# Destination of the element-wise result in the row-maximum pass of a two-layer graph attention kernel in raw Bass

A Trainium2 kernel in raw Bass, reviewed for correctness before it was run.

## The reference

~~~python
import numpy as np
import jax
import jax.numpy as jnp
def _softmax(x, axis=-1):
    return jax.nn.softmax(x, axis=axis)
def _gelu(x):
    return jax.nn.gelu(x, approximate=True)
def _silu(x):
    return jax.nn.silu(x)
def _sigmoid(x):
    return jax.nn.sigmoid(x)
def _layernorm(x, axis=-1, eps=1e-05):
    m = jnp.mean(x, axis=axis, keepdims=True)
    v = jnp.var(x, axis=axis, keepdims=True)
    return (x - m) / jnp.sqrt(v + eps)
def _scatter_add(tgt, idx, src, axis=0):
    return tgt.at[idx].add(src)
def _segment_sum(src, seg, n):
    return jax.ops.segment_sum(src, seg, n)
kernel_name = 'mk_adj_resnorm_d2_adj_r2_afcbfd'
def setup_inputs(seed: int=0):
    np.random.seed(seed)
    _w = jnp.asarray
    def _rec_inputs():
        import jax
        import jax.numpy as jnp
        _gk = jax.random.key(seed)
        x = -0.0002928 + 1 * jax.random.normal(jax.random.fold_in(_gk, 1), (8, 1024, 128), jnp.float32)
        _a = jax.random.bernoulli(jax.random.fold_in(_gk, 2), 0.0078125, (8, 1024, 1024))
        _a = jnp.logical_or(_a, jnp.swapaxes(_a, -1, -2))
        _a = jnp.logical_or(_a, jnp.eye(1024, dtype=bool))
        adj = _a.astype(jnp.int32)
        return (x, adj)
    x, adj = _rec_inputs()
    def _L0_gnn_setup():
        import jax, jax.numpy as jnp
        import numpy as np
        UNITS = 128
        NUM_HEADS = 8
        HEAD_DIM = UNITS // NUM_HEADS
        B, N = (8, 1024)
        key = jax.random.key(seed)
        ks = jax.random.split(key, 7)
        node_features = jax.random.normal(ks[0], (B, N, UNITS), dtype=jnp.float32)
        adjacency_matrix = jax.random.randint(ks[1], (B, N, N), 0, 2, dtype=jnp.int32)
        s = 1.0 / np.sqrt(UNITS)
        Wq = jax.random.normal(ks[2], (UNITS, UNITS), dtype=jnp.float32) * s
        Wk = jax.random.normal(ks[3], (UNITS, UNITS), dtype=jnp.float32) * s
        Wv = jax.random.normal(ks[4], (UNITS, UNITS), dtype=jnp.float32) * s
        Wo = jax.random.normal(ks[5], (UNITS, UNITS), dtype=jnp.float32) * s
        bo = jnp.zeros((UNITS,), dtype=jnp.float32)
        return {'node_features': node_features, 'adjacency_matrix': adjacency_matrix, 'Wq': Wq, 'Wk': Wk, 'Wv': Wv, 'Wo': Wo, 'bo': bo}
    _L0_gnn_all = _L0_gnn_setup()
    _L0_gnn_in = {k: v for k, v in _L0_gnn_all.items() if k in ('Wq', 'Wk', 'Wv', 'Wo', 'bo')}
    del _L0_gnn_all
    def _L1_gnn_setup():
        import jax, jax.numpy as jnp
        import numpy as np
        B, S, DIN, DOUT = (8, 1024, 128, 128)
        ALPHA = 0.2
        NEG = -9000000000000000.0
        key = jax.random.key(seed)
        k1, k2, k3, k4 = jax.random.split(key, 4)
        x = jax.random.normal(k1, (B, S, DIN), dtype=jnp.float32)
        adj = jax.random.randint(k2, (B, S, S), 0, 2, dtype=jnp.int32)
        limW = float(np.sqrt(6.0 / (DIN + DOUT)))
        lima = float(np.sqrt(6.0 / (2 * DOUT + 1)))
        W = jax.random.uniform(k3, (DOUT, DIN), jnp.float32, -limW, limW)
        a = jax.random.uniform(k4, (1, 2 * DOUT), jnp.float32, -lima, lima)
        return {'x': x, 'adj': adj, 'W': W, 'a': a}
    _L1_gnn_all = _L1_gnn_setup()
    _L1_gnn_in = {k: v for k, v in _L1_gnn_all.items() if k in ('W', 'a')}
    del _L1_gnn_all
    return {'x': x, 'adj': adj, 'L0_gnn_Wq': _L0_gnn_in['Wq'], 'L0_gnn_Wk': _L0_gnn_in['Wk'], 'L0_gnn_Wv': _L0_gnn_in['Wv'], 'L0_gnn_Wo': _L0_gnn_in['Wo'], 'L0_gnn_bo': _L0_gnn_in['bo'], 'L1_gnn_W': _L1_gnn_in['W'], 'L1_gnn_a': _L1_gnn_in['a']}
def reference(x, adj, L0_gnn_Wq, L0_gnn_Wk, L0_gnn_Wv, L0_gnn_Wo, L0_gnn_bo, L1_gnn_W, L1_gnn_a):
    import jax
    import jax.numpy as jnp
    def _L0_gnn_ref(node_features, adjacency_matrix, Wq, Wk, Wv, Wo, bo):
        import jax, jax.numpy as jnp
        import numpy as np
        UNITS = 128
        NUM_HEADS = 8
        HEAD_DIM = UNITS // NUM_HEADS
        B, N = (8, 1024)
        b, n, _ = node_features.shape
        h, d = (NUM_HEADS, HEAD_DIM)
        q = (node_features @ Wq).reshape(b, n, h, d).transpose(0, 2, 1, 3)
        k = (node_features @ Wk).reshape(b, n, h, d).transpose(0, 2, 1, 3)
        v = (node_features @ Wv).reshape(b, n, h, d).transpose(0, 2, 1, 3)
        scores = jnp.einsum('bhqd,bhkd->bhqk', q, k) / jnp.sqrt(jnp.float32(d))
        mask = adjacency_matrix[:, None, :, :] > 0
        scores = jnp.where(mask, scores, jnp.float32(-1000000000.0))
        w = jax.nn.softmax(scores, axis=-1)
        ctx = jnp.einsum('bhqk,bhkd->bhqd', w, v)
        ctx = ctx.transpose(0, 2, 1, 3).reshape(b, n, h * d)
        return ctx @ Wo + bo
    def _L1_gnn_ref(x, adj, W, a):
        import jax, jax.numpy as jnp
        import numpy as np
        B, S, DIN, DOUT = (8, 1024, 128, 128)
        ALPHA = 0.2
        NEG = -9000000000000000.0
        h = jnp.einsum('bsf,of->bso', x, W)
        a1 = a[0, :DOUT]
        a2 = a[0, DOUT:]
        f_i = h @ a1
        f_j = h @ a2
        e = f_i[:, :, None] + f_j[:, None, :]
        e = jnp.where(e >= 0, e, ALPHA * e)
        att = jnp.where(adj > 0, e, NEG)
        att = jax.nn.softmax(att, axis=2)
        h_prime = jnp.einsum('bij,bjo->bio', att, h)
        return h_prime
    x = _layernorm(x + _L0_gnn_ref(x, adj, L0_gnn_Wq, L0_gnn_Wk, L0_gnn_Wv, L0_gnn_Wo, L0_gnn_bo), axis=-1)
    x = _layernorm(x + _L1_gnn_ref(x, adj, L1_gnn_W, L1_gnn_a), axis=-1)
    return x
_drawn_inputs = setup_inputs
def setup_inputs(seed=0):
    import zlib
    import numpy as np
    out = dict(_drawn_inputs(seed))
    spreads = {'L0_gnn_bo': (0.0, 0.1)}
    factors = {}
    for name, (base, spread) in spreads.items():
        noise = np.random.default_rng([zlib.crc32(name.encode()), seed]).standard_normal(out[name].shape)
        drawn = base * np.exp(spread * noise) if base else spread * noise
        out[name] = jnp.asarray(drawn.astype(out[name].dtype))
    for name, factor in factors.items():
        out[name] = (out[name] * factor).astype(out[name].dtype)
    return out
~~~

## The kernel before

This version failed with a data race:

~~~text
RaceCondition: Single-core race (core 0)
WRITE(junk) without proper synchronization with prior op WRITE(junk) which is DVE instruction #23, but this WRITE is only synchronized with DVE instructions through #21.
Prior Instruction I-1880 : DVE TENSOR_TENSOR_REDUCE_ADD_MAX out=[dt.bfloat16@junk_set:[[1024, 128], [1, 1024]], dt.float32@rowmax_set:[[64, 128], [1, 1]]] in=[dt.float32@slot1_set:[[1024, 128], [1, 1024]], dt.bfloat16@biasN_set:[[8192, 128], [1, 1024]], -300000000000000000000000000000000000000, 1] isa_opcode=174 verify=True op_name=TENSOR_TENSOR_REDUCE_ADD_MAX rd1_en=True subdim=0 shape=CustomDveShape.TTSS imm2=0.0 row=1 perf_max=0 stateful=False 
Current Instruction I-1885 : DVE TENSOR_TENSOR_REDUCE_ADD_MAX out=[dt.bfloat16@junk_set:[[1024, 128], [1, 1024]], dt.float32@rowmax_set+1:[[64, 128], [1, 1]]] in=[dt.float32@slot2_set:[[1024, 128], [1, 1024]], dt.bfloat16@biasN_set+1024:[[8192, 128], [1, 1024]], -300000000000000000000000000000000000000, 1] isa_opcode=174 verify=True op_name=TENSOR_TENSOR_REDUCE_ADD_MAX rd1_en=True subdim=0 shape=CustomDveShape.TTSS imm2=0.0 row=1 perf_max=0 stateful=False 
~~~

~~~python
from contextlib import ExitStack
import concourse.bass as bass
from concourse import mybir
ALU = mybir.AluOpType
ACT = mybir.ActivationFunctionType
F32 = mybir.dt.float32
BF16 = mybir.dt.bfloat16
I32 = mybir.dt.int32
AX_X = mybir.AxisListType.X
BIG = 1.0e9
FLOOR = -1.0e8
EPS = 1e-5
ALPHA = 0.2
KPART = (0, 0, 1, 1, 0, 2)
QPART = (0, 1, 0, 1, 2, 0)
BLOCKS = len(KPART)
def build(nc, x, xT, adj, adjT, Wq, Wk, Wv, Wo, bo, W, a, out):
    B, N, D = x.shape
    H = 8
    HD = D // H
    T = N // 128
    HALF = N // 2
    CH = T // 2
    HG = 4
    NG = H // HG
    SCALE = 1.0 / float(HD) ** 0.5
    KROWS = BLOCKS * HD
    SROWS = KROWS + 3
    HW = D + 3
    VW = 32
    with ExitStack() as ctx:
        def sb(name, shape, dt):
            return ctx.enter_context(nc.sbuf_tensor(name, shape, dt))
        def sem(name):
            return ctx.enter_context(nc.semaphore(name))
        slots = [ctx.enter_context(nc.psum_tensor(f"slot{i}", [128, N], F32)) for i in range(3)]
        acc = ctx.enter_context(nc.psum_tensor("acc", [128, N], F32))
        ident = sb("ident", [128, 128], F32)
        identb = sb("identb", [128, 128], BF16)
        ones = sb("ones", [128, 128], F32)
        negones = sb("negones", [128, 128], F32)
        wq = sb("wq", [D, D], F32)
        wk = sb("wk", [D, D], F32)
        wv = sb("wv", [D, D], F32)
        wo = sb("wo", [D, D], F32)
        w_of = sb("w_of", [D, D], F32)
        acol = sb("acol", [D, 2], F32)
        a1wide = sb("a1wide", [D, D], F32)
        wh = sb("wh", [D, D + 2], F32)
        u1wide = sb("u1wide", [D, 2, D], F32)
        bo_all = sb("bo_all", [128, D], F32)
        exponent = sb("exponent", [128, T], F32)
        carrier = sb("carrier", [128, H * T + 2], F32)
        xT_sb = sb("xT_sb", [D, N], F32)
        x_sb = sb("x_sb", [128, T, D], F32)
        xb = sb("xb", [128, T, D], F32)
        raw = [sb(f"raw{i}", [128, 2, N], I32) for i in range(2)]
        biasT = sb("biasT", [128, T, N], BF16)
        biasN = sb("biasN", [128, T, N], BF16)
        rest = sb("rest", [128, N], F32)
        parts = [[sb(f"{n}part{i}", [128, N], BF16) for i in range(3)] for n in "qk"]
        qst = sb("qst", [SROWS, H, N], BF16)
        kst = sb("kst", [SROWS, H, N], BF16)
        vst = sb("vst", [128, T, H, VW], F32)
        vsum = sb("vsum", [128, H, VW], F32)
        junk = sb("junk", [128, N], BF16)
        rowmax = sb("rowmax", [128, H * T], F32)
        negmax = sb("negmax", [128, H * T], F32)
        negrest = sb("negrest", [H * T, 128], F32)
        negparts = [sb(f"negpart{i}", [H * T, 128], BF16) for i in range(3)]
        weights = sb("weights", [128, T, N], F32)
        ctxT = sb("ctxT", [128, NG, N], F32)
        ctxn = sb("ctxn", [128, T, D], F32)
        fix = sb("fix", [128, 4, H, HD], F32)
        den = sb("den", [128, T, H], F32)
        empty = sb("empty", [128, T, H], F32)
        rden = sb("rden", [128, T, H], F32)
        ctxnT = sb("ctxnT", [D, N], F32)
        y = sb("y", [128, T, D], F32)
        x1 = sb("x1", [128, T, D], F32)
        x1T = sb("x1T", [D, N], F32)
        stats = sb("stats", [128, T, 6], F32)
        meanvar = sb("meanvar", [128, T, 2], F32)
        vareps = sb("vareps", [128, T], F32)
        rstd = sb("rstd", [128, T], F32)
        hst = sb("hst", [128, T, HW], F32)
        hsum = sb("hsum", [128, HW], F32)
        running = sb("running", [128, N], F32)
        nbmax = sb("nbmax", [128, T], F32)
        shift = sb("shift", [128, T], F32)
        diag = sb("diag", [128, T, 128], F32)
        row1 = rest
        row2 = sb("row2", [128, N], F32)
        scratch = nc.dram_tensor("parts_scratch", [2, 3, H, HD, N], BF16, kind="Internal").ap()
        negscratch = nc.dram_tensor("neg_scratch", [3, H * T, 128], BF16, kind="Internal").ap()
        jobs = ["q", "k", "v", "vsum"]
        jobs += [("max", h, t) for h in range(H) for t in range(T)]
        jobs += ["negmax"]
        jobs += [("unit", g, t, i) for g in range(NG) for t in range(T) for i in range(HG)]
        jobs += ["ctx0", "ctx1", "ctxT", "wo", "x1T", "h0", "h1", "hsum", "runT", "row1", "row2",
                 "out0", "out1"]
        slot_of = {j: n % 3 for n, j in enumerate(jobs)}
        use_of = {j: n // 3 for n, j in enumerate(jobs)}
        uses = [sum(1 for j in jobs if slot_of[j] == s) for s in range(3)]
        slot_full = [sem(f"slot{i}_full") for i in range(3)]
        slot_free = [sem(f"slot{i}_free") for i in range(3)]
        def take(eng, b, job):
            s, k = slot_of[job], use_of[job]
            eng.wait_ge(slot_free[s], b * uses[s] + k)
            return slots[s]
        def filled(ins, job):
            ins.then_inc(slot_full[slot_of[job]], 1)
        def read(eng, b, job):
            s, k = slot_of[job], use_of[job]
            eng.wait_ge(slot_full[s], b * uses[s] + k + 1)
            return slots[s]
        def release(ins, job):
            ins.then_inc(slot_free[slot_of[job]], 1)
        def released(eng, b, job):
            s, k = slot_of[job], use_of[job]
            eng.wait_ge(slot_free[s], b * uses[s] + k + 1)
        def alone(eng, at):
            eng.memset(carrier[:, at:at + 1], 0.0)
        consts_in = sem("consts_in")
        bo_in = sem("bo_in")
        consts_made = sem("consts_made")
        setup_mm = sem("setup_mm")
        setup_copied = sem("setup_copied")
        x_in = sem("x_in")
        raw_in = [sem(f"raw{i}_in") for i in range(2)]
        masks_made = sem("masks_made")
        part0_made = sem("part0_made")
        parts_made = sem("parts_made")
        parts_out = sem("parts_out")
        stacks_in = sem("stacks_in")
        vsum_made = sem("vsum_made")
        negparts_made = sem("negparts_made")
        negparts_out = sem("negparts_out")
        negmax_made = sem("negmax_made")
        units_used = sem("units_used")
        acc_full = sem("acc_full")
        acc_read = sem("acc_read")
        ctxn_made = sem("ctxn_made")
        xb_made = sem("xb_made")
        vareps_made = sem("vareps_made")
        rstd_made = sem("rstd_made")
        x1_made = sem("x1_made")
        running_made = sem("running_made")
        diag_made = sem("diag_made")
        logits_made = sem("logits_made")
        logits_masked = sem("logits_masked")
        weights_made = sem("weights_made")
        y_out = sem("y_out")
        out_done = sem("out_done")
        dve_step = sem("dve_step")
        pool_step = sem("pool_step")
        DVE_STEPS = 46
        SETUP_STEPS = 1
        block = ctx.enter_context(nc.Block())
        bo_row = bo.rearrange("(o d) -> o d", o=1)
        @block.sync
        def _(sp):
            for dst, src in ((wq, Wq), (wk, Wk), (wv, Wv), (wo, Wo), (w_of, W),
                             (acol, a.rearrange("o (c d) -> d (o c)", c=2))):
                with nc.allow_non_contiguous_dma(reason="a is 256 numbers"):
                    sp.dma_start(dst[:], src).then_inc(consts_in, 16)
            sp.dma_start(bo_all[:], bo_row.to_broadcast([128, D])).then_inc(bo_in, 16)
            with sp.Fori(0, B) as b:
                sp.wait_ge(slot_full[slot_of["v"]], b * uses[slot_of["v"]])
                sp.wait_ge(xb_made, b)
                sp.dma_start(xT_sb[:], xT[b]).then_inc(x_in, 16)
                sp.dma_start(x_sb[:], x[b].rearrange("(t p) d -> p t d", p=128)).then_inc(x_in, 16)
                for c in range(2 * CH):
                    src = (adjT if c < CH else adj)[b].rearrange("(t p) n -> p t n", p=128)
                    t0 = 2 * (c % CH)
                    if c >= 2:
                        sp.wait_ge(masks_made, b * 2 * CH + c - 1)
                    else:
                        sp.wait_ge(masks_made, b * 2 * CH)
                    sp.dma_start(raw[c % 2][:], src[:, t0:t0 + 2, :]).then_inc(raw_in[c % 2], 16)
                for s in range(2):
                    sp.wait_ge(parts_made, 2 * b + s + 1)
                    for i in range(3):
                        sp.dma_start(scratch[s, i].rearrange("h d n -> (h d) n"),
                                     parts[s][i][:]).then_inc(parts_out, 16)
                sp.wait_ge(parts_out, b * 96 + 96)
                sp.wait_ge(units_used, b * H * T)
                for r in range(BLOCKS):
                    rows = slice(r * HD, (r + 1) * HD)
                    sp.dma_start(qst[rows], scratch[0, QPART[r]].rearrange("h d n -> d h n")).then_inc(stacks_in, 16)
                    sp.dma_start(kst[rows], scratch[1, KPART[r]].rearrange("h d n -> d h n")).then_inc(stacks_in, 16)
                sp.wait_ge(negparts_made, b + 1)
                for i in range(3):
                    sp.dma_start(negscratch[i], negparts[i][:]).then_inc(negparts_out, 16)
                sp.wait_ge(negparts_out, b * 48 + 48)
                sp.dma_start(qst[KROWS:SROWS],
                             negscratch.rearrange("i (h t) n -> i h (t n)", h=H)).then_inc(negmax_made, 16)
                sp.wait_ge(y_out, b + 1)
                sp.dma_start(out[b].rearrange("(t p) d -> p t d", p=128), y[:]).then_inc(out_done, 16)
            sp.wait_ge(out_done, 16 * B)
        @block.tensor
        def _(pe):
            kw = dict(start=True, stop=True)
            pe.wait_ge(consts_in, 96)
            pe.wait_ge(consts_made, 2)
            pe.transpose(slots[0][:, 0:D], w_of[:], ident[:])
            pe.matmul(slots[0][:, D:D + 2], w_of[:], acol[:], **kw)
            pe.matmul(slots[0][:, 256:256 + D], w_of[:], a1wide[:], **kw).then_inc(setup_mm, 1)
            pe.wait_ge(setup_copied, 1)
            with pe.Fori(0, B) as b:
                pe.wait_ge(x_in, b * 32 + 32)
                for job, w in (("q", wq), ("k", wk)):
                    ps = take(pe, b, job)
                    for c in range(2):
                        cols = slice(c * HALF, (c + 1) * HALF)
                        mm = pe.matmul(ps[:, cols], w[:], xT_sb[:, cols], **kw)
                    filled(mm, job)
                ps = take(pe, b, "v")
                for t in range(T):
                    mm = pe.matmul(ps[:, t * 128:(t + 1) * 128], xT_sb[:, t * 128:(t + 1) * 128], wv[:], **kw)
                filled(mm, "v")
                ps = take(pe, b, "vsum")
                released(pe, b, "v")
                for t in range(T):
                    mm = pe.matmul(ps[:, 0:H * VW], ones[:], vst[:, t].rearrange("p h d -> p (h d)"),
                                   start=(t == 0), stop=(t == T - 1))
                filled(mm, "vsum")
                pe.wait_ge(stacks_in, b * 32 * BLOCKS + 32 * BLOCKS)
                for h in range(H):
                    for t in range(T):
                        ps = take(pe, b, ("max", h, t))
                        for c in range(2):
                            cols = slice(c * HALF, (c + 1) * HALF)
                            mm = pe.matmul(ps[:, cols], qst[0:KROWS, h, t * 128:(t + 1) * 128],
                                           kst[0:KROWS, h, cols], **kw)
                        filled(mm, ("max", h, t))
                ps = take(pe, b, "negmax")
                pe.wait_ge(dve_step, SETUP_STEPS + b * DVE_STEPS + NEG_STEP)
                filled(pe.matmul(ps[0:H * T, 0:128], negmax[:], ident[:], **kw), "negmax")
                pe.wait_ge(negmax_made, b * 16 + 16)
                pe.wait_ge(masks_made, (b + 1) * 2 * CH)
                def scores(g, t, i):
                    h = g * HG + i
                    job = ("unit", g, t, i)
                    ps = take(pe, b, job)
                    for c in range(2):
                        cols = slice(c * HALF, (c + 1) * HALF)
                        pe.matmul(ps[:, cols], identb[:], biasT[:, t, cols], start=True, stop=False)
                        mm = pe.matmul(ps[:, cols], kst[:, h, t * 128:(t + 1) * 128], qst[:, h, cols],
                                       start=False, stop=True)
                    filled(mm, job)
                def context(g, t):
                    quad = g * T + t
                    for i in range(HG):
                        released(pe, b, ("unit", g, t, i))
                    if t == 0:
                        pe.wait_ge(acc_read, b * NG + g)
                    for c in range(2):
                        cols = slice(c * HALF, (c + 1) * HALF)
                        for i in range(HG):
                            mm = pe.matmul(acc[VW * i:VW * (i + 1), cols], vst[:, t, g * HG + i],
                                           weights[:, (HG * quad + i) % 8, cols],
                                           start=(t == 0), stop=(t == T - 1))
                    mm.then_inc(units_used, HG)
                quads = [(g, t) for g in range(NG) for t in range(T)]
                for n, (g, t) in enumerate(quads):
                    for i in range(HG):
                        scores(g, t, i)
                    if n:
                        context(*quads[n - 1])
                context(*quads[-1])
                for k in range(2):
                    job = f"ctx{k}"
                    ps = take(pe, b, job)
                    pe.wait_ge(acc_read, b * NG + NG)
                    for t in range(4):
                        for g in range(NG):
                            mm = pe.transpose(ps[:, (t * NG + g) * 128:(t * NG + g + 1) * 128],
                                              ctxT[:, g, (4 * k + t) * 128:(4 * k + t + 1) * 128], ident[:])
                    filled(mm, job)
                ps = take(pe, b, "ctxT")
                pe.wait_ge(ctxn_made, 2 * b + 2)
                for t in range(T):
                    mm = pe.transpose(ps[:, t * 128:(t + 1) * 128], ctxn[:, t], ident[:])
                filled(mm, "ctxT")
                ps = take(pe, b, "wo")
                released(pe, b, "ctxT")
                for t in range(T):
                    mm = pe.matmul(ps[:, t * 128:(t + 1) * 128], ctxnT[:, t * 128:(t + 1) * 128], wo[:], **kw)
                filled(mm, "wo")
                ps = take(pe, b, "x1T")
                pe.wait_ge(x1_made, b + 1)
                for t in range(T):
                    mm = pe.transpose(ps[:, t * 128:(t + 1) * 128], x1[:, t], ident[:])
                filled(mm, "x1T")
                released(pe, b, "x1T")
                for k in range(2):
                    job = f"h{k}"
                    ps = take(pe, b, job)
                    for t in range(4):
                        mm = pe.matmul(ps[:, t * 256:t * 256 + D + 2],
                                       x1T[:, (4 * k + t) * 128:(4 * k + t + 1) * 128], wh[:], **kw)
                    filled(mm, job)
                ps = take(pe, b, "hsum")
                for k in range(2):
                    released(pe, b, f"h{k}")
                for t in range(T):
                    mm = pe.matmul(ps[:, 0:HW], ones[:], hst[:, t], start=(t == 0), stop=(t == T - 1))
                filled(mm, "hsum")
                ps = take(pe, b, "runT")
                pe.wait_ge(running_made, b + 1)
                for t in range(T):
                    mm = pe.transpose(ps[:, t * 128:(t + 1) * 128], running[:, t * 128:(t + 1) * 128], ident[:])
                filled(mm, "runT")
                for k in range(2):
                    job = f"row{k + 1}"
                    ps = take(pe, b, job)
                    pe.wait_ge(diag_made, b + 1)
                    for c in range(2):
                        cols = slice(c * HALF, (c + 1) * HALF)
                        pe.matmul(ps[:, cols], u1wide[:, k], x1T[:, cols], start=True, stop=False)
                        mm = pe.matmul(ps[:, cols], negones[:],
                                       diag[:, 4 * c:4 * c + 4].rearrange("p t n -> p (t n)"),
                                       start=False, stop=True)
                    filled(mm, job)
                for k in range(2):
                    job = f"out{k}"
                    ps = take(pe, b, job)
                    pe.wait_ge(weights_made, b * T + T)
                    for t in range(4):
                        for j in range(T):
                            mm = pe.matmul(ps[:, t * 256:t * 256 + HW],
                                           weights[:, j, (4 * k + t) * 128:(4 * k + t + 1) * 128],
                                           hst[:, j], start=(j == 0), stop=(j == T - 1))
                    filled(mm, job)
        @block.scalar
        def _(act):
            act.wait_ge(setup_mm, 1)
            act.activation(wh[:], slots[0][:, 0:D + 2], ACT.Copy)
            act.activation(u1wide[:, 1], slots[0][:, 256:256 + D], ACT.Copy, scale=ALPHA)
            act.activation(u1wide[:, 0], slots[0][:, 256:256 + D], ACT.Copy).then_inc(setup_copied, 1)
            with act.Fori(0, B) as b:
                for s, job in enumerate("qk"):
                    ps = read(act, b, job)
                    act.wait_ge(parts_out, b * 96)
                    act.activation(parts[s][0][:], ps[:], ACT.Copy).then_inc(part0_made, 1)
                ps = read(act, b, "vsum")
                act.wait_ge(ctxn_made, 2 * b)
                ins = act.activation(vsum[:].rearrange("p h d -> p (h d)"), ps[:, 0:H * VW], ACT.Copy)
                release(ins, "vsum")
                n = 0
                for g in range(NG):
                    for t in range(T):
                        for i in range(HG):
                            ps = read(act, b, ("unit", g, t, i))
                            if n >= 8:
                                act.wait_ge(units_used, b * H * T + n - 7 + (-(n - 7)) % HG)
                            else:
                                act.wait_ge(units_used, b * H * T)
                                if n == 0:
                                    act.wait_ge(y_out, b)
                            ins = act.activation(weights[:, n % 8], ps[:], ACT.Exp, scale=SCALE)
                            release(ins, ("unit", g, t, i))
                            n += 1
                ps = read(act, b, "ctxT")
                release(act.activation(ctxnT[:], ps[:], ACT.Copy), "ctxT")
                ps = read(act, b, "x1T")
                release(act.activation(x1T[:], ps[:], ACT.Copy), "x1T")
                for k in range(2):
                    ps = read(act, b, f"h{k}")
                    view = ps[:].rearrange("p (t w) -> p t w", w=256)[:, :, 0:D + 2]
                    ins = act.activation(hst[:, 4 * k:4 * k + 4, 0:D + 2], view, ACT.Copy)
                    release(ins, f"h{k}")
                ps = read(act, b, "hsum")
                release(act.activation(hsum[:], ps[:, 0:HW], ACT.Copy), "hsum")
                for k, row in enumerate((row1, row2)):
                    ps = read(act, b, f"row{k + 1}")
                    release(act.activation(row[:], ps[:], ACT.Copy), f"row{k + 1}")
                for t in range(T):
                    act.wait_ge(logits_masked, b * T + t + 1)
                    act.activation(weights[:, t], weights[:, t], ACT.Exp).then_inc(weights_made, 1)
        @block.gpsimd
        def _(pool):
            pool.memset(ones[:], 1.0)
            pool.memset(negones[:], -1.0)
            pool.memset(exponent[:], -0.5).then_inc(pool_step, 1)
            pool.wait_ge(pool_step, 1)
            pool.affine_select(out=ident[:], in_=ones[:], compare_op=ALU.is_equal, fill=0.0, base=0,
                               pattern=[[-1, 128]], channel_multiplier=1).then_inc(pool_step, 1)
            pool.wait_ge(pool_step, 2)
            pool.tensor_copy(identb[:], ident[:]).then_inc(consts_made, 1)
            pool.wait_ge(bo_in, 16)
            with pool.Fori(0, B) as b:
                pool.wait_ge(x_in, b * 32 + 32)
                pool.wait_ge(x1_made, b)
                pool.tensor_tensor(xb[:], x_sb[:], bo_all[:].unsqueeze(1).to_broadcast([128, T, D]),
                                   ALU.add).then_inc(xb_made, 1)
                pool.wait_ge(vareps_made, 2 * b + 1)
                pool.tensor_tensor(rstd[:], vareps[:], exponent[:], ALU.pow).then_inc(rstd_made, 1)
                for t in range(T):
                    pool.wait_ge(logits_made, b * T + t + 1)
                    pool.tensor_tensor(weights[:, t], weights[:, t], biasT[:, t],
                                       ALU.add).then_inc(logits_masked, 1)
                pool.wait_ge(vareps_made, 2 * b + 2)
                pool.tensor_tensor(rstd[:], vareps[:], exponent[:], ALU.pow).then_inc(rstd_made, 1)
        @block.vector
        def _(dve):
            steps = [0]
            base = [0]
            def link(ins):
                steps[0] += 1
                ins.then_inc(dve_step, 1)
                dve.wait_ge(dve_step, base[0] + steps[0])
            dve.wait_ge(consts_in, 96)
            dve.memset(kst[KROWS:SROWS], 1.0)
            dve.memset(hst[:, :, D + 2:HW], 1.0)
            link(dve.memset(vst[:, :, :, HD:VW], 0.0))
            dve.memset(vst[:, :, :, HD:HD + 1], 1.0)
            dve.tensor_copy(a1wide[:], acol[:, 0:1].to_broadcast([D, D])).then_inc(consts_made, 1)
            assert steps[0] == SETUP_STEPS
            def layernorm(b, k, src, dst):
                for t in range(T):
                    ins = dve.bn_stats(stats[:, t], src[:, t])
                link(ins)
                alone(dve, H * T + k)
                for t in range(T):
                    ins = dve.bn_aggr(meanvar[:, t], stats[:, t])
                link(ins)
                dve.tensor_scalar(vareps[:], meanvar[:, :, 1], EPS, None, ALU.add).then_inc(vareps_made, 1)
                dve.wait_ge(rstd_made, 2 * b + k + 1)
                for t in range(T):
                    ins = dve.tensor_scalar(dst[:, t], src[:, t], meanvar[:, t, 0:1], rstd[:, t:t + 1],
                                            ALU.subtract, ALU.mult)
                return ins
            with dve.Fori(0, B) as b:
                base[0] = SETUP_STEPS + b * DVE_STEPS
                steps[0] = 0
                for c in range(2 * CH):
                    dve.wait_ge(raw_in[c % 2], (b * CH + c // 2 + 1) * 16)
                    if c == 0:
                        dve.wait_ge(logits_masked, b * T)
                    t0 = 2 * (c % CH)
                    dst = (biasT if c < CH else biasN)[:, t0:t0 + 2, :]
                    dve.tensor_scalar(dst, raw[c % 2][:], 0, -BIG, ALU.is_le, ALU.mult).then_inc(masks_made, 1)
                for s, job in enumerate("qk"):
                    ps = read(dve, b, job)
                    dve.wait_ge(part0_made, 2 * b + s + 1)
                    ins = dve.tensor_tensor(rest[:], ps[:], parts[s][0][:], ALU.subtract)
                    release(ins, job)
                    released(dve, b, job)
                    link(dve.tensor_copy(parts[s][1][:], rest[:]))
                    ins = dve.tensor_tensor(parts[s][2][:], rest[:], parts[s][1][:], ALU.subtract)
                    ins.then_inc(parts_made, 1)
                    dve.wait_ge(parts_made, 2 * b + s + 1)
                ps = read(dve, b, "v")
                ins = dve.tensor_copy(vst[:, :, :, 0:HD], ps[:].rearrange("p (t h d) -> p t h d", t=T, h=H))
                release(ins, "v")
                for h in range(H):
                    for t in range(T):
                        ps = read(dve, b, ("max", h, t))
                        if h == 0 and t == 0:
                            link(dve.memset(rowmax[:], 0.0))
                        alone(dve, h * T + t)
                        ins = dve.tensor_tensor_reduce(junk[:], ps[:], biasN[:, t], 1.0, -3.0e38, ALU.add,
                                                       ALU.max, rowmax[:, h * T + t:h * T + t + 1])
                        release(ins, ("max", h, t))
                for t in range(T - 3, T):
                    released(dve, b, ("max", H - 1, t))
                link(dve.tensor_scalar(negmax[:], rowmax[:], FLOOR, -1.0, ALU.max, ALU.mult))
                assert steps[0] == NEG_STEP, ("neg", steps[0])
                ps = read(dve, b, "negmax")
                neg = ps[0:H * T, 0:128]
                dve.wait_ge(negparts_out, b * 48)
                link(dve.tensor_copy(negparts[0][:], neg))
                ins = dve.tensor_tensor(negrest[:], neg, negparts[0][:], ALU.subtract)
                release(ins, "negmax")
                released(dve, b, "negmax")
                link(dve.tensor_copy(negparts[1][:], negrest[:]))
                dve.tensor_tensor(negparts[2][:], negrest[:], negparts[1][:], ALU.subtract).then_inc(negparts_made, 1)
                for g in range(NG):
                    dve.wait_ge(units_used, b * H * T + (g + 1) * HG * T)
                    dve.tensor_copy(ctxT[:, g], acc[:]).then_inc(acc_read, 1)
                for k in range(2):
                    ps = read(dve, b, f"ctx{k}")
                    view = ps[:].rearrange("p (t h d) -> p t h d", t=4, h=H)
                    tt = slice(4 * k, 4 * k + 4)
                    link(dve.tensor_scalar(empty[:, tt], view[:, :, :, HD], 0.0, None, ALU.is_equal))
                    link(dve.scalar_tensor_tensor(out=den[:, tt], in0=empty[:, tt], scalar=float(N),
                                                  in1=view[:, :, :, HD], op0=ALU.mult, op1=ALU.add))
                    link(dve.reciprocal(rden[:, tt], den[:, tt]))
                    released(dve, b, "vsum")
                    link(dve.tensor_tensor(fix[:], empty[:, tt].unsqueeze(3).to_broadcast([128, 4, H, HD]),
                                           vsum[:, :, 0:HD].unsqueeze(1).to_broadcast([128, 4, H, HD]), ALU.mult))
                    ins = dve.tensor_tensor(fix[:], view[:, :, :, 0:HD], fix[:], ALU.add)
                    release(ins, f"ctx{k}")
                    released(dve, b, f"ctx{k}")
                    ins = dve.tensor_tensor(ctxn[:, tt].rearrange("p t (h d) -> p t h d", h=H), fix[:],
                                            rden[:, tt].unsqueeze(3).to_broadcast([128, 4, H, HD]), ALU.mult)
                    ins.then_inc(ctxn_made, 1)
                ps = read(dve, b, "wo")
                dve.wait_ge(xb_made, b + 1)
                dve.wait_ge(out_done, b * 16)
                ins = dve.tensor_tensor(y[:].rearrange("p t d -> p (t d)"), ps[:],
                                        xb[:].rearrange("p t d -> p (t d)"), ALU.add)
                release(ins, "wo")
                released(dve, b, "wo")
                ins = layernorm(b, 0, y, x1)
                ins.then_inc(x1_made, 1)
                for k in range(2):
                    released(dve, b, f"h{k}")
                link(dve.tensor_scalar(running[:], biasT[:, 0], hst[:, 0, D + 1:D + 2], None, ALU.add))
                for t in range(1, T):
                    ins = dve.scalar_tensor_tensor(out=running[:], in0=biasT[:, t], scalar=hst[:, t, D + 1:D + 2],
                                                   in1=running[:], op0=ALU.add, op1=ALU.max)
                    if t < T - 1:
                        link(ins)
                ins.then_inc(running_made, 1)
                ps = read(dve, b, "runT")
                ins = dve.tensor_reduce(nbmax[:], ps[:].rearrange("p (t n) -> p t n", t=T), AX_X, ALU.max)
                release(ins, "runT")
                released(dve, b, "runT")
                link(dve.tensor_tensor(nbmax[:], nbmax[:], hst[:, :, D], ALU.add))
                link(dve.scalar_tensor_tensor(out=shift[:], in0=nbmax[:], scalar=ALPHA, in1=nbmax[:],
                                              op0=ALU.mult, op1=ALU.max))
                dve.tensor_tensor(diag[:], ident[:].unsqueeze(1).to_broadcast([128, T, 128]),
                                  shift[:].unsqueeze(2).to_broadcast([128, T, 128]), ALU.mult).then_inc(diag_made, 1)
                link(dve.tensor_scalar(rden[:, :, 0], hst[:, :, D + 1], ALPHA, None, ALU.mult))
                for k in range(2):
                    released(dve, b, f"row{k + 1}")
                dve.wait_ge(units_used, (b + 1) * H * T)
                for t in range(T):
                    link(dve.tensor_scalar(weights[:, t], row1[:], hst[:, t, D + 1:D + 2], None, ALU.add))
                    ins = dve.scalar_tensor_tensor(out=weights[:, t], in0=row2[:], scalar=rden[:, t, 0:1],
                                                   in1=weights[:, t], op0=ALU.add, op1=ALU.max)
                    ins.then_inc(logits_made, 1)
                released(dve, b, "hsum")
                for k in range(2):
                    ps = read(dve, b, f"out{k}")
                    view = ps[:].rearrange("p (t w) -> p t w", w=256)
                    tt = slice(4 * k, 4 * k + 4)
                    dcol = view[:, :, D + 2]
                    link(dve.tensor_scalar(empty[:, tt, 0], dcol, 0.0, None, ALU.is_equal))
                    link(dve.scalar_tensor_tensor(out=den[:, tt, 0], in0=empty[:, tt, 0], scalar=float(N),
                                                  in1=dcol, op0=ALU.mult, op1=ALU.add))
                    link(dve.reciprocal(den[:, tt, 1], den[:, tt, 0]))
                    link(dve.tensor_tensor(empty[:, tt, 1], empty[:, tt, 0], den[:, tt, 1], ALU.mult))
                    for t in range(4):
                        u = 4 * k + t
                        ins = dve.scalar_tensor_tensor(out=y[:, u], in0=view[:, t, 0:D], scalar=den[:, u, 1:2],
                                                       in1=x1[:, u], op0=ALU.mult, op1=ALU.add)
                    release(ins, f"out{k}")
                    released(dve, b, f"out{k}")
                    for t in range(4):
                        u = 4 * k + t
                        ins = dve.scalar_tensor_tensor(out=y[:, u], in0=hsum[:, 0:D], scalar=empty[:, u, 1:2],
                                                       in1=y[:, u], op0=ALU.mult, op1=ALU.add)
                    link(ins)
                layernorm(b, 1, y, y).then_inc(y_out, 1)
                assert steps[0] == DVE_STEPS, steps[0]
NEG_STEP = 4
_OUT = (8, 1024, 128)
def kernel(x, adj, L0_gnn_Wq, L0_gnn_Wk, L0_gnn_Wv, L0_gnn_Wo, L0_gnn_bo, L1_gnn_W, L1_gnn_a):
    import numpy as np
    import concourse.bacc as bacc
    from concourse.bass_utils import run_bass_kernel_spmd
    x, adj = np.asarray(x), np.asarray(adj)
    ins = {
        "x": x, "xT": np.ascontiguousarray(x.transpose(0, 2, 1)),
        "adj": adj, "adjT": np.ascontiguousarray(adj.transpose(0, 2, 1)),
        "Wq": np.asarray(L0_gnn_Wq), "Wk": np.asarray(L0_gnn_Wk), "Wv": np.asarray(L0_gnn_Wv),
        "Wo": np.asarray(L0_gnn_Wo), "bo": np.asarray(L0_gnn_bo), "W": np.asarray(L1_gnn_W),
        "a": np.asarray(L1_gnn_a),
    }
    nc = bacc.Bacc("TRN2", target_bir_lowering=False, num_devices=1)
    arrays, args = {}, []
    for name, v in ins.items():
        arrays[f"in_{name}"] = v
        args.append(nc.dram_tensor(f"in_{name}", v.shape, mybir.dt.from_np(v.dtype), kind="ExternalInput").ap())
    args.append(nc.dram_tensor("out_0", _OUT, F32, kind="ExternalOutput").ap())
    build(nc, *args)
    r = run_bass_kernel_spmd(nc, [arrays], core_ids=[0])
    return r.results[0]["out_0"]
~~~

## The change

The kernel runs masked multi-head attention and a GAT layer, each followed by a residual and a layer norm, over eight graphs with hand-placed semaphores. The row-maximum pass adds the mask bias to each score tile with `tensor_tensor_reduce` and keeps only the accumulator column in `rowmax`. The element-wise result is not needed, so the shared `junk` scratch is dropped and the sum goes back into the PSUM slot it was read from. The slot handshake that already guards the tile then also orders these throw-away writes.

~~~diff
--- before.py
+++ after.py
@@ -62,9 +62,8 @@
         qst = sb("qst", [SROWS, H, N], BF16)
         kst = sb("kst", [SROWS, H, N], BF16)
         vst = sb("vst", [128, T, H, VW], F32)
         vsum = sb("vsum", [128, H, VW], F32)
-        junk = sb("junk", [128, N], BF16)
         rowmax = sb("rowmax", [128, H * T], F32)
         negmax = sb("negmax", [128, H * T], F32)
         negrest = sb("negrest", [H * T, 128], F32)
         negparts = [sb(f"negpart{i}", [H * T, 128], BF16) for i in range(3)]
@@ -460,9 +459,9 @@
                         ps = read(dve, b, ("max", h, t))
                         if h == 0 and t == 0:
                             link(dve.memset(rowmax[:], 0.0))
                         alone(dve, h * T + t)
-                        ins = dve.tensor_tensor_reduce(junk[:], ps[:], biasN[:, t], 1.0, -3.0e38, ALU.add,
+                        ins = dve.tensor_tensor_reduce(ps[:], ps[:], biasN[:, t], 1.0, -3.0e38, ALU.add,
                                                        ALU.max, rowmax[:, h * T + t:h * T + t + 1])
                         release(ins, ("max", h, t))
                 for t in range(T - 3, T):
                     released(dve, b, ("max", H - 1, t))
~~~

## The check

The check is the build for the chip, then a run in the instruction-level simulator with its race detector on. The run must end, and the outputs must be finite and agree with the reference within bounds. The ways it can end:

A. it passes
B. a data race: two accesses to the same memory (SBUF, PSUM or DRAM) that nothing orders, a PSUM bank conflict among them
C. a semaphore race: a wait that different increments can meet, or an increment or clear that is not ordered with a wait and can change what the wait sees
D. deadlock or hang: instructions wait on each other for ever, whether the build finds the cycle, the simulator stops, or the run times out
E. NaN or inf turns up in an output or on the way
F. wrong values: finite, but they differ from the reference by more than the check allows
G. a read of memory that was never written or still holds another tile's data, or an access out of bounds
H. the build refuses the kernel: no space, an operand or instruction that the hardware rules do not allow, or a check of the builder such as low-precision accumulation
I. the chip stops the program with an error

## The review, before the run

**The changed write.** The old race was DVE #23 against a later DVE write of `junk`, with DVE ordered only through #21. Each write now lands in `slots[s]`.
- Jobs (0,0), (0,1) and (0,2) use slots 1, 2 and 0, so neighbouring writes touch different tensors.
- The next write to slot 1 is job (0,3). Its `read` waits for a PE fill. That fill waited on `slot_free[1]`, which `release(ins, ("max", h, t))` raises from the earlier reduce.
- The chain DVE → PE → DVE therefore orders write after write. The old run already relied on such chains: PE refilled slot 1 after ACT's read of "k", ordered only through DVE.

**Other outputs of the same instruction.** `rowmax` columns are distinct, and the memset before them is linked. `alone` already wrote neighbouring `carrier` columns with no wait between that covers the earlier one, and the old run did not flag them, so strided columns are told apart. The three `released` waits before `negmax` cover the last reduce.

**Legality.** The output is now fp32 in PSUM. The PSUM page of the Trainium skill allows VectorE four-byte writes there and at most one PSUM tensor input; `biasN` is in SBUF. Input and output patterns are identical, so the in-place access is element by element. Three slots and `acc` at two banks each make eight banks.

**PSUM state.** Every later fill starts with `start=True`, so DVE leftovers are overwritten. Context groups use separate quadrants (`VW * i`) and banks.

**Slot counts.** There are 4+64+1+64+13 = 146 jobs, giving uses of 49, 49 and 48. Every job is filled once and released once: q, k, v, max, negmax, ctx, wo, runT and out by DVE, the rest by ACT.

**Step count.** 2 + 1 + 1 + 2 + 8 + 2 + 7 + 2 + 1 + 8 + 10 + 2 = 46, matching `DVE_STEPS`; `NEG_STEP` is 4.

**Unit pipeline.** Unit 8 needs `units_used` at 4, which comes from context(0,0), issued before scores(0,2). Unit 12 needs 8, from context(0,1), issued before scores(0,3). There is no cycle. Each b adds 16 × 4 = 64 = H·T. `acc_read` guards `acc` between groups.

**Later code, beyond where the old run stopped.**
- `negparts` and `negrest`: linked or `released`; the DMA waits on `negparts_made`, and reuse waits on `negparts_out`.
- `fix`, `den`, `empty`, `rden`: every dependent pair has a link or a `released` between.
- `rstd` and `vareps`: Pool and DVE alternate through `vareps_made` and `rstd_made`.
- - `running`: each in-place maximum but the last is linked; PE waits on `running_made`.
- `weights`: DVE waits on all `units_used`; then `logits_made`, `logits_masked`, `weights_made`; the next batch waits on `y_out`.
- `row1` aliases `rest`: ACT's write follows DVE's split, and the next split follows DVE's own linked reads.
- `y`: rewritten only after `out_done`.
- `biasT`: the next batch waits on `logits_masked`; PE's reads finished earlier.
- `qst`, `kst`: SP waits for the previous batch's `units_used`; scratch reads finished before PE's `stacks_in` wait passed.

**DMA semaphores.** Waits are on full totals (32, 96, 192, 48). `raw_in` has one transfer in flight per semaphore.

**Uninitialised reads.** The `vst` padding, the ones rows of `kst` and the last column of `hst` are set. PSUM views read only filled columns: 130 of 256 for h, 131 for out.

**Numerics.** Three-part bf16 splits with six products keep near-fp32 scores. `negmax` is added from the same product, so exponents stay near or below zero. Self loops mean no row is empty. The second layer's shift is the leaky maximum over neighbours. The layouts of `negscratch`, ctx, `diag` and out check by index.

**Space.** SBUF use falls by 2 KiB.

**Least trust.** The `tensor_tensor_reduce(ps[:], ps[:], ...)` line: a custom DVE instruction whose output has moved to PSUM, in place. Next is the long unexecuted tail.

Chances: A 0.79, B 0.07, C 0.02, D 0.02, E 0.01, F 0.03, G 0.01, H 0.04, I 0.01.

Forecast: A.

## The result

The version passed the check.

## Why

**What the earlier race was.** Five DVE instructions come before the loop. In the first trip eight mask ops, three ops each for q and k, and the `vst` copy bring the count to 20. The linked `memset(rowmax[:], 0.0)` is #21, the `alone` memset is #22 and the first reduce is #23. This matches the report: #23 writes `junk`, while the next reduce "is only synchronized with DVE instructions through #21". No wait on DVE covered #23, because `release` only raises a semaphore and DVE did not wait on it before the next `junk` write.

**Why the new destination has no such pair.** Jobs (0,0), (0,1) and (0,2) stand at positions 4, 5 and 6 of `jobs`, so `n % 3` gives slots 1, 2 and 0. Neighbouring reduces therefore write different PSUM tensors. Slot 1 is next written by job (0,3).
- PE refills it only after `eng.wait_ge(slot_free[s], b * uses[s] + k)`, which needs the release attached to reduce (0,0).
- DVE enters reduce (0,3) only after `read` sees that refill.

The path DVE → PE → DVE orders the two writes without a new semaphore. A destination fixed to one slot would have broken this, since it would write a slot that PE may be filling or that still holds unread scores.

**Leftover sums in PSUM.** No later reader takes them. Each later fill opens its columns with `start=True`, or is a transpose. An accumulating matmul without that first flag could have added onto the leftovers.

**Legality.** `ps` is fp32, and the only other tensor input, `biasN`, is in SBUF. The PSUM page of the Trainium skill asks for four-byte VectorE writes and at most one PSUM tensor input. `junk` was bfloat16; a bfloat16 view of the slot would have broken the first rule. The build accepted the instruction as written.

**The kept result.** Each reduce writes its own `rowmax` column, after the linked memset. Before `negmax`, `for t in range(T - 3, T)` waits on jobs (7,5), (7,6) and (7,7). These are three consecutive jobs, so they cover all three slots and therefore every release. Waiting on (7,5) alone would leave the last two reduces unordered with the `negmax` read.

**The tail.** The earlier run reported its race in the first maximum pass, so the code after that has only this pass as evidence.
- The links add up to 4 + 2 + 8 + 2 + 7 + 2 + 1 + 8 + 10 + 2 = 46, which is `DVE_STEPS`. The code asserts this total; without the assert, a wrong total would shift every `dve_step` target from the second trip on.
- In `context`, four heads accumulate in the same banks over eight values of `t`. They stay apart because `VW` = 32 gives each head its own quadrant. With two heads in one quadrant, one head's `start` could clear another's written-bits.
- Units 8 and 12 need `units_used` at 4 and 8. These come from context(0,0) and context(0,1), which PE issues before those units' scores.

**Not settled.** Whether the `alone` memsets are needed, and whether a linked or threefold `junk` would also have passed, was not run. The margin of the outputs inside the bounds is not shown.

## On a chip

The pass shows ordering and values as the simulator models them; no chip run is shown, so chip timing and the custom reduce writing its PSUM input in place are open there. The Trainium skill's page on VectorE perf modes describes an op that also writes out its accumulator as two instructions, and nothing shown says how the semaphore increment on this reduce sits against the `rowmax` write on the chip.

## The review in hindsight

The forecast was right. The deciding step was to follow slot 1 from job (0,0) to job (0,3) and name the chain "DVE → PE → DVE". That shows the existing handshake orders the new writes, where neighbouring `junk` writes had no wait between them that covered the earlier one.

The review also used the earlier run well. The two neighbouring `carrier` memsets precede the reported instruction and were not flagged, so strided column writes are told apart. PE's refill of slot 1 after ACT's read of "k", ordered only through DVE, was not flagged either.

It named the in-place reduce as the least trusted line and closed it on dtype, the single PSUM input and identical patterns. One real limit is that much of the unexecuted tail was closed in summary lines without quoted waits, for example `rstd`, `row1` and `weights`. Those statements agree with the code, but a reader has to look the lines up again.

## What to carry to other kernels

A throw-away output is still a write: in raw Bass, two DVE writes to the same bytes of one scratch need an order, and program order did not satisfy the race detector here. When such an output is moved into a buffer that already has a full/free handshake, check that neighbouring writes land in different buffers, that reuse of one buffer passes through the handshake, and that the next producer overwrites what is left there. When the buffer is in PSUM, check as well that the element is four bytes wide and that the instruction has at most one PSUM tensor input.
